# A change to a kernel

A Trainium2 kernel in raw Bass. Each change is traced through the code before it is run; then its result is given, and at the end why.

## The inputs

The reference program's inputs, by name, type and shape:

~~~text
x: float32 [6250, 128]
src: int32 [106250]
dst: int32 [106250]
edge_attr_128: float32 [106250, 128]
edge_weight: float32 [106250]
L0_gnn_W1: float32 [3, 128, 128]
L0_gnn_b1: float32 [3, 128]
L0_gnn_g1: float32 [3, 128]
L0_gnn_be1: float32 [3, 128]
L0_gnn_W2: float32 [3, 128, 128]
L0_gnn_b2: float32 [3, 128]
L0_gnn_gbn: float32 [2, 128]
L0_gnn_bbn: float32 [2, 128]
L1_gnn_W1: float32 [128, 128]
L1_gnn_b1: float32 [128]
L1_gnn_W2: float32 [128, 128]
L1_gnn_b2: float32 [128]
L2_gnn_W_l: float32 [128, 128]
L2_gnn_b_l: float32 [128]
L2_gnn_W_r: float32 [128, 128]
L2_gnn_gamma: float32 [128]
L2_gnn_beta: float32 [128]
L3_gnn_W_pool: float32 [128, 128]
L3_gnn_b_pool: float32 [128]
L3_gnn_W1_self: float32 [128, 128]
L3_gnn_W1_neigh: float32 [128, 128]
L3_gnn_b1: float32 [128]
L3_gnn_W2_self: float32 [128, 128]
L3_gnn_W2_neigh: float32 [128, 128]
L3_gnn_b2: float32 [128]
~~~

## The kernel

This version passes the check below. Parts that the changes do not touch are left out, as marked.

~~~python
import numpy as np
from contextlib import ExitStack
import concourse.bass as bass
from concourse import mybir
N = 6250
E = 106250
D = 128
GT = 8
G = 2 * -(-E // (2 * 128 * GT))
T = G * GT
EP = T * 128
GE = GT * 128
W = 128
NCOPY = 4
NR = N + 150
BLK = 625
NBLK = N // BLK
TN = 125
TPB = BLK // TN
YW = D + 1
BIG = 3.0e38
MAX_PASS = 4
BN_EPS = 1e-5
NORM_EPS = 1e-12
def build_program(nc, a, out):
    F32, I32, BF16 = mybir.dt.float32, mybir.dt.int32, mybir.dt.bfloat16
    ALU, ACT, AX = mybir.AluOpType, mybir.ActivationFunctionType, mybir.AxisListType
    ctx = ExitStack()
    with ctx:
        def sb(name, shape, dt=F32):
            return ctx.enter_context(nc.sbuf_tensor(name, shape, dt))
        def sem(name):
            return ctx.enter_context(nc.semaphore(name))
        table = nc.dram_tensor("table", [NR, D], F32).ap()
        ysum = [nc.dram_tensor(f"ysum{k}", [NR, YW], F32).ap() for k in range(NCOPY)]
        start_penalty = nc.dram_tensor("start_penalty", [G, GE], F32).ap()
        X = sb("X", [128, N])
        H = sb("H", [128, N + W])
        A = sb("A", [128, N + W])
        B = sb("B", [128, N])
        DEG = sb("DEG", [128, N + W])
        WS = H
        gbuf = [sb(f"gbuf{b}", [128, GT, D]) for b in range(2)]
        sel = [sb(f"sel{b}", [128, GT, W]) for b in range(2)]
        SS = [sb(f"SS{b}", [128, BLK]) for b in range(2)]
        ST = [sb(f"ST{b}", [128, TPB, D]) for b in range(2)]
        src_i = sb("src_i", [128, T + 2 * GT], I32)
# ... lines 48 to 55 left out
        ident = sb("ident", [128, 128])
# ... lines 57 to 65 left out
        cf = sb("cf", [128, 5])
# ... lines 67 to 70 left out
        wt = {n: weights[:, i, :] for i, n in enumerate(wnames)}
        vec = {n: vectors[:, i:i + 1] for i, n in enumerate(vnames)}
# ... lines 73 to 80 left out
        before = B[:, 0:GE].rearrange("p (k e) -> p k e", k=GT)
# ... lines 82 to 102 left out
        PS = ctx.enter_context(nc.psum_tensor("PS", [128, 4096], F32))
        blk_ps = [PS[:, 1024 * b:1024 * b + BLK] for b in range(2)]
        row_ps = [PS[:, 2048 + 1024 * b:2048 + 1024 * b + TPB * 128] for b in range(2)]
# ... lines 106 to 125 left out
        ysum_zeroed = sem("ysum_zeroed")
# ... lines 127 to 131 left out
        pass_clear = sem("pass_clear")
# ... lines 133 to 138 left out
        lin_src = sem("lin_src")
        lin_full = sem("lin_full")
        lin_taken = sem("lin_taken")
        aff_done = sem("aff_done")
# ... lines 143 to 146 left out
        ss_ready = sem("ss_ready")
        ss_kept = sem("ss_kept")
        rows_full = sem("rows_full")
        rows_staged = sem("rows_staged")
# ... lines 151 to 171 left out
        scattered = [sem(f"scattered{k}") for k in range(NCOPY)]
# ... lines 173 to 180 left out
        def cols(i, b):
            return bass.ds(i * (2 * BLK) + b * BLK, BLK)
        def tiles(i, b, ahead=0):
            return bass.ds(i * (2 * GT) + (b + ahead) * GT, GT)
        def bc(col, n):
            return col.to_broadcast([128, n])
        def rows_written(eng, n):
            for b in range(2):
                eng.wait_ge(rows_out[b], 16 * (NBLK // 2) * n)
# ... lines 190 to 206 left out
        def q_sel(q):
            return q * (G + 1) - (1 if q > MAX_PASS else 0)
        def gathered_value(q, i):
            return i * (16 * GT) + 16 * GT * (1 + q * (G // 2))
        def pe_sum(pe, q, extra=None):
# ... lines 212 to 226 left out
        def pe_max(pe, q):
            def weigh(i, b):
                pe.wait_ge(gathered[b], gathered_value(q, i))
                pe.wait_ge(diag_ready, i * 2 + (b + 1))
                pe.wait_ge(scanned, i * 2 + (b + 1))
                for k in range(GT):
                    last = nc.tensor.matmul(msg_ps[b][:, k * 128:(k + 1) * 128], gbuf[b][:, k, :],
                                            diag[:, k, :], start=True, stop=True)
                last.then_inc(msg_full, 1)
            def ends(i, b):
                pe.wait_ge(scanned, i * 2 + (b + 3))
                pe.wait_ge(rev_kept, i * 2 + (b + 1))
                for k in range(GT):
                    last = nc.tensor.transpose(rev_ps[:, k * 128:(k + 1) * 128],
                                               scan[b][:, k * 128:(k + 1) * 128], ident[:, :])
                last.then_inc(rev_full, 1)
                pe.wait_ge(rev_kept, i * 2 + (b + 2))
                pe.wait_ge(sel_ready, q_sel(q) + i * 2 + (b + 1))
                pe.wait_ge(placed, q * G + i * 2 + (b + 1))
                for k in range(GT):
                    last = nc.tensor.matmul(agg_ps[b], scan_rows[:, k, :], sel[b][:, k, :],
                                            start=(k == 0), stop=(k == GT - 1))
                last.then_inc(summed, 1)
            weigh(0, 0)
            with pe.Fori(0, G // 2 - 1) as i:
                weigh(i, 1)
                ends(i, 0)
                weigh(i + 1, 0)
                ends(i, 1)
            weigh(G // 2 - 1, 1)
            ends(G // 2 - 1, 0)
            ends(G // 2 - 1, 1)
            pe.wait_ge(placed, G * (q + 1) + 2)
        def act_max(act):
            def diagonals(i, b):
                act.wait_ge(msg_full, i * 2 + (b + 2))
                for k in range(GT):
                    last = nc.scalar.activation(diag[:, k, :], ident[:, :], ACT.Copy,
                                                scale=ew[:, bass.ds(i * (2 * GT) + (b * GT + k), 1)])
                last.then_inc(diag_ready, 1)
            def keep(i, b):
                act.wait_ge(rev_full, i * 2 + (b + 1))
                act.wait_ge(summed, MAX_PASS * G + i * 2 + (b + 2))
                nc.scalar.activation(scan_rows_flat, rev_ps, ACT.Copy).then_inc(rev_kept, 1)
            diagonals(0, 0)
            with act.Fori(0, G // 2 - 1) as i:
                diagonals(i, 1)
                keep(i, 0)
                diagonals(i + 1, 0)
                keep(i, 1)
            diagonals(G // 2 - 1, 1)
            keep(G // 2 - 1, 0)
            keep(G // 2 - 1, 1)
        def dve_max(dve, q, clears):
            fill_first(dve)
            dve_clear(dve)
            dve.wait_ge(pass_clear, clears)
            with dve.Fori(0, G // 2) as i:
                for b in range(2):
# ... lines 286 to 290 left out
                    nc.vector.tensor_tensor_scan(scan[b], pen[b], msg_ps[b], scan[1 - b][:, GE - 1:GE],
                                                 ALU.add, ALU.max).then_inc(scanned, 1)
                    fill_slots(dve, i, b, 2)
                    build_sel(dve, sel[b], at, is_end).then_inc(sel_ready, 1)
                    dve.wait_ge(summed, q * G + i * 2 + (b + 3))
                    dve.wait_ge(placed, q * G + i * 2 + (b + 2))
                    nc.vector.tensor_tensor(out=A[:, bass.ds(base, W)], in0=A[:, bass.ds(base, W)],
                                            in1=agg_ps[b], op=ALU.add).then_inc(placed, 1)
            dve.wait_ge(placed, 2 + G * (q + 1))
        def sp_max(sp):
            with sp.Fori(0, G // 2) as i:
                for b in range(2):
                    sp.wait_ge(scanned, i * 2 + (b + 1))
                    sp.dma_start(pen[b], start_penalty[bass.ds(i * 2 + b, 1), :].to_broadcast([128, GE])
                                 ).then_inc(pen_in[b], 16)
        def dve_clear(dve, extra=None):
            nc.vector.memset(A[:, :], 0.0).then_inc(pass_clear, 1)
            if extra is not None:
                nc.vector.memset(extra[:, :], 0.0).then_inc(pass_clear, 1)
        def fill_slots(dve, i, b, ahead):
            nc.vector.tensor_copy(idx_slot[b][:, :], src_i[:, tiles(i, b, ahead)]).then_inc(idx_ready, 1)
        def fill_first(dve):
            for b in range(2):
                nc.vector.tensor_copy(idx_slot[b][:, :], src_i[:, b * GT:(b + 1) * GT]).then_inc(idx_ready, 1)
        def build_sel(dve, where, at, scale=None):
            if scale is None:
                return nc.vector.tensor_tensor(
                    out=where[:, :, :], in0=iota[:, :].unsqueeze(1).to_broadcast([128, GT, W]),
                    in1=keyloc[:, at(0, GT)].unsqueeze(2).to_broadcast([128, GT, W]), op=ALU.is_equal)
            for k in range(GT):
                last = nc.vector.tensor_scalar(where[:, k, :], iota[:, :], keyloc[:, at(k, 1)],
                                               scale[:, at(k, 1)], ALU.is_equal, ALU.mult)
            return last
        def dve_sum(dve, q, extra=None, scale=None, extra_cols=None, clears=0):
            def one_group(i, b, ahead):
                g = b + ahead
                at = lambda k, n: bass.ds(i * (2 * GT) + (g * GT + k), n)
                if extra_cols is not None:
                    nc.vector.tensor_copy(col_slot[g % 2][:, :], extra_cols[:, at(0, GT)])
                build_sel(dve, sel[g % 2], at, scale).then_inc(sel_ready, 1)
            fill_first(dve)
            dve_clear(dve, extra)
            one_group(0, 0, 0)
            dve.wait_ge(pass_clear, clears)
            with dve.Fori(0, G // 2) as i:
                for b in range(2):
                    base = dve.value_load(base_i[0:1, bass.ds(i * 2 + b, 1)], min_val=0, max_val=N)
                    one_group(i, b, 1)
                    dve.wait_ge(summed, q * G + i * 2 + (b + 3))
                    fill_slots(dve, i, b, 2)
                    dve.wait_ge(placed, q * G + i * 2 + (b + 2))
                    last = nc.vector.tensor_tensor(out=A[:, bass.ds(base, W)], in0=A[:, bass.ds(base, W)],
                                                   in1=agg_ps[b], op=ALU.add)
                    if extra is not None:
                        last = nc.vector.tensor_tensor(out=extra[:, bass.ds(base, W)],
                                                       in0=extra[:, bass.ds(base, W)],
                                                       in1=extra_ps[b], op=ALU.add)
                    last.then_inc(placed, 1)
            dve.wait_ge(placed, 2 + G * (q + 1))
        def block_matmul(ps, left, src, i, b, start, stop):
            nc.tensor.matmul(ps[:, 0:512], left, src[:, bass.ds(i * (2 * BLK) + b * BLK, 512)],
                             start=start, stop=stop)
            return nc.tensor.matmul(ps[:, 512:BLK], left,
                                    src[:, bass.ds(i * (2 * BLK) + (b * BLK + 512), BLK - 512)],
                                    start=start, stop=stop)
        def pe_linear(pe, n, terms, after_src=None, free=None):
            with pe.Fori(0, NBLK // 2) as i:
                for b in range(2):
                    if after_src is not None:
                        pe.wait_ge(after_src[0], after_src[1] + i * 2 + (b + 1))
                    if free is not None:
                        pe.wait_ge(free[0], free[1])
                    pe.wait_ge(lin_taken, NBLK * n + i * 2 + (b + 1))
                    for j, (w, src) in enumerate(terms):
                        last = block_matmul(blk_ps[b], wt[w], src, i, b, j == 0, j == len(terms) - 1)
                    last.then_inc(lin_full, 1)
            pe.wait_ge(lin_taken, NBLK * (n + 1) + 2)
        def act_linear(act, n, func, bias, dst):
            with act.Fori(0, NBLK // 2) as i:
                for b in range(2):
                    act.wait_ge(lin_full, NBLK * n + i * 2 + (b + 1))
                    nc.scalar.activation(dst[:, cols(i, b)], blk_ps[b], func, bias=vec[bias]).then_inc(lin_taken, 1)
        def act_rows_of(act, r, src, after):
            with act.Fori(0, NBLK // 2) as i:
                for b in range(2):
                    act.wait_ge(after[0], after[1] + i * 2 + (b + 1))
                    act.wait_ge(rows_full, NBLK * r + i * 2 + (b + 1))
                    nc.scalar.activation(SS[b][:, :], src[:, cols(i, b)], ACT.Copy).then_inc(ss_ready, 1)
                    act_row(act, r, i, b)
        def act_affine(act, m, src, dst=None, ss=None):
            act.wait_ge(bn_coef, m + 1)
            def both(i):
                for b in range(2):
                    if ss is not None:
                        act.wait_ge(rows_full, NBLK * ss + i * 2 + (b + 1))
                        act.wait_ge(ss_kept, NBLK * ss + i * 2 + (b + 1))
                    ins = nc.scalar.activation(dst[:, cols(i, b)] if ss is None else SS[b][:, :],
                                               src[:, cols(i, b)], ACT.Relu, bias=cf[:, 4:5], scale=cf[:, 3:4])
                    if ss is None:
                        ins.then_inc(aff_done, 1)
                    else:
                        ins.then_inc(ss_ready, 1)
                        act_row(act, ss, i, b)
            first = 1 if ss == 0 else 0
            if first:
                both(0)
            with act.Fori(first, NBLK // 2) as i:
                both(i)
        def dve_stats(dve, n, s, src):
            with dve.Fori(0, NBLK // 2) as i:
                for b in range(2):
                    dve.wait_ge(lin_taken, NBLK * n + i * 2 + (b + 3))
                    for h, (lo, w) in enumerate(((0, 313), (313, 312))):
                        nc.vector.bn_stats(stats[:, bass.ds(i * 4 + (2 * b + h), 1), :].rearrange("p a s -> p (a s)"),
                                           src[:, bass.ds(i * (2 * BLK) + (b * BLK + lo), w)]
                                           ).then_inc(stats_done, 1)
        def dve_batchnorm(dve, m, gamma, beta):
            dve.wait_ge(stats_done, 2 * NBLK * (m + 1))
            nc.vector.bn_aggr(mv[:, :], stats[:, :, :].rearrange("p a s -> p (a s)")).then_inc(bn_var, 1)
            dve.wait_ge(bn_sd, m + 1)
            link(dve, nc.vector.reciprocal(cf[:, 1:2], cf[:, 0:1]))
            link(dve, nc.vector.tensor_tensor(out=cf[:, 3:4], in0=cf[:, 1:2], in1=vec[gamma], op=ALU.mult))
            link(dve, nc.vector.tensor_tensor(out=cf[:, 2:3], in0=cf[:, 3:4], in1=mv[:, 0:1], op=ALU.mult))
            nc.vector.tensor_tensor(out=cf[:, 4:5], in0=vec[beta], in1=cf[:, 2:3],
                                    op=ALU.subtract).then_inc(bn_coef, 1)
        def act_batchnorm(act, m):
            act.wait_ge(bn_var, m + 1)
            nc.scalar.activation(cf[:, 0:1], mv[:, 1:2], ACT.Sqrt, bias=eps_bn[:, :]).then_inc(bn_sd, 1)
        def pe_rows(pe, r):
            with pe.Fori(0, NBLK // 2) as i:
                for b in range(2):
                    pe.wait_ge(ss_ready, NBLK * r + i * 2 + (b + 1))
                    pe.wait_ge(rows_staged, NBLK * r + i * 2 + (b + 1))
                    for j in range(TPB):
                        last = nc.tensor.transpose(row_ps[b][0:TN, j * 128:(j + 1) * 128],
                                                   SS[b][:, j * TN:(j + 1) * TN], ident[:, :])
                    last.then_inc(rows_full, 1)
            pe.wait_ge(rows_staged, NBLK * (r + 1) + 2)
        def act_row(act, r, i, b):
            act.wait_ge(rows_full, NBLK * r + i * 2 + (b + 3))
            if r or not isinstance(i, int):
                act.wait_ge(rows_out[b], 16 * (NBLK // 2) * r + i * 16)
            nc.scalar.activation(ST[b][0:TN, :, :], row_ps[b][0:TN, :].rearrange("p (j f) -> p j f", j=TPB),
                                 ACT.Copy).then_inc(rows_staged, 1)
        def sp_rows(sp, r, where):
            with sp.Fori(0, NBLK // 2) as i:
                for b in range(2):
                    sp.wait_ge(rows_staged, NBLK * r + i * 2 + (b + 3))
                    sp.dma_start(where[cols(i, b), :].rearrange("(j p) f -> p j f", p=TN),
                                 ST[b][0:TN, :, :]).then_inc(rows_out[b], 16)
        def dve_center(dve, n, term, after=None):
            with dve.Fori(0, NBLK // 2) as i:
                for b in range(2):
                    if after is not None:
                        dve.wait_ge(after[0], after[1] + i * 2 + (b + 1))
                    nc.vector.tensor_tensor(out=X[:, cols(i, b)], in0=X[:, cols(i, b)],
                                            in1=term[:, cols(i, b)], op=ALU.add).then_inc(added, 1)
            with dve.Fori(0, NBLK // 2) as i:
                for b in range(2):
                    dve.wait_ge(mean_full, NBLK * n + i * 2 + (b + 1))
                    nc.vector.tensor_tensor(out=X[:, cols(i, b)], in0=X[:, cols(i, b)],
                                            in1=blk_ps[b], op=ALU.subtract).then_inc(centered, 1)
        def pe_center(pe, n):
            with pe.Fori(0, NBLK // 2) as i:
                for b in range(2):
                    pe.wait_ge(added, NBLK * n + i * 2 + (b + 1))
                    pe.wait_ge(centered, NBLK * n + i * 2 + (b + 1))
                    block_matmul(blk_ps[b], mean_m[:, :], X, i, b, True, True).then_inc(mean_full, 1)
            pe.wait_ge(centered, NBLK * (n + 1) + 2)
        def act_norm(act, n, src, sq, eps, after, keep=None, rows=None):
            with act.Fori(0, NBLK // 2) as i:
                for b in range(2):
                    act.wait_ge(after[0], after[1] + i * 2 + (b + 1))
                    nc.scalar.activation(sq[:, cols(i, b)], src[:, cols(i, b)], ACT.Square).then_inc(sq_ready, 1)
            with act.Fori(0, NBLK // 2) as i:
                for b in range(2):
                    act.wait_ge(norm_full, NBLK * n + i * 2 + (b + 1))
                    nc.scalar.activation(sq[:, cols(i, b)], blk_ps[b], ACT.Sqrt, bias=eps).then_inc(sd_ready, 1)
            if rows is not None:
                with act.Fori(0, NBLK // 2) as i:
                    for b in range(2):
                        act.wait_ge(ss_ready, NBLK * rows + i * 2 + (b + 1))
                        if keep is not None:
                            nc.scalar.activation(keep[:, cols(i, b)], SS[b][:, :], ACT.Copy).then_inc(ss_kept, 1)
                        act_row(act, rows, i, b)
        def pe_norm(pe, n, sq, left):
            with pe.Fori(0, NBLK // 2) as i:
                for b in range(2):
                    pe.wait_ge(sq_ready, NBLK * n + i * 2 + (b + 1))
                    pe.wait_ge(sd_ready, NBLK * n + i * 2 + (b + 1))
                    block_matmul(blk_ps[b], left[:, :], sq, i, b, True, True).then_inc(norm_full, 1)
            pe.wait_ge(sd_ready, NBLK * (n + 1) + 2)
        def dve_norm(dve, n, src, sq, floor=None, relu=False, dst=None, rows=None, kept=None):
            with dve.Fori(0, NBLK // 2) as i:
                for b in range(2):
# ... lines 486 to 495 left out
                    if rows is not None:
                        dve.wait_ge(rows_full, NBLK * rows + i * 2 + (b + 1))
                        if kept is not None:
                            dve.wait_ge(ss_kept, kept + i * 2 + (b + 1))
                    to = SS[b][:, :] if rows is not None else dst[:, cols(i, b)]
                    if relu:
                        ins = nc.vector.scalar_tensor_tensor(out=to, in0=src[:, cols(i, b)], scalar=0.0, in1=r,
                                                             op0=ALU.max, op1=ALU.mult)
                    else:
                        ins = nc.vector.tensor_tensor(out=to, in0=src[:, cols(i, b)], in1=r, op=ALU.mult)
                    ins.then_inc(ss_ready if rows is not None else scaled, 1)
            if rows is not None:
                dve.wait_ge(ss_ready, NBLK * (rows + 1))
        def dve_times(dve, dst, other, op, tell, after=None):
            with dve.Fori(0, NBLK // 2) as i:
                for b in range(2):
                    if after is not None:
                        dve.wait_ge(after[0], after[1] + i * 2 + (b + 1))
                    nc.vector.tensor_tensor(out=dst[:, cols(i, b)], in0=dst[:, cols(i, b)],
                                            in1=other[:, cols(i, b)], op=op).then_inc(tell, 1)
        def dve_keep(dve, r):
            with dve.Fori(0, NBLK // 2) as i:
                for b in range(2):
                    dve.wait_ge(ss_ready, NBLK * r + i * 2 + (b + 1))
                    nc.vector.tensor_copy(H[:, cols(i, b)], SS[b][:, :]).then_inc(ss_kept, 1)
        chained = [0]
        def link(dve, ins):
            chained[0] += 1
            ins.then_inc(dve_chain, 1)
            dve.wait_ge(dve_chain, chained[0])
        def dve_scatter(dve):
# ... lines 527 to 558 left out
        def pe_scatter(pe):
            def key_rows(b):
                for k in range(GT):
                    last = nc.tensor.matmul(keyrow_ps[:, k * 128:(k + 1) * 128], bc(col_slot[b][:, k:k + 1], 128),
                                            ident[:, :], start=True, stop=True)
                last.then_inc(kr_full, 1)
# ... lines 565 to 567 left out
            with pe.Fori(0, G // 2) as i:
                for b in range(2):
# ... lines 570 to 581 left out
                    for k in range(GT):
                        last = nc.tensor.matmul(v_ps[:, k, 0:YW], mcount[:, k, :], xwin[b], start=True, stop=True)
                    last.then_inc(v_full, 1)
            pe.wait_ge(v_kept, G + 1)
        def act_scatter(act):
            PER_COPY = 16 * GT // NCOPY
            def one_group(i, b):
                act.wait_ge(m_full, i * 2 + (b + 3))
                act.wait_ge(v_full, i * 2 + (b + 2))
                nc.scalar.activation(mcount, m_ps.rearrange("p (k e) -> p k e", k=GT), ACT.Copy).then_inc(m_kept, 1)
                act.wait_ge(v_full, i * 2 + (b + 3))
                if not isinstance(i, int):
                    for c in range(NCOPY):
                        act.wait_ge(scattered[c], i * (2 * PER_COPY) + PER_COPY * (b - 1))
                nc.scalar.activation(summed_rows[b], v_ps[:, :, 0:YW], ACT.Copy).then_inc(v_kept, 1)
            for b in range(2):
                one_group(0, b)
            with act.Fori(1, G // 2) as i:
                for b in range(2):
                    one_group(i, b)
        def pool_scatter(pool):
            added_to = [pool.alloc_register(f"added_to{c}") for c in range(NCOPY)]
            for c in range(NCOPY):
                pool.reg_mov(added_to[c], 16)
            def one_group(i, b):
                pool.wait_ge(row_idx, i * 2 + (b + 1))
                pool.wait_ge(v_kept, i * 2 + (b + 2))
                for k in range(GT):
                    c = k % NCOPY
                    if k >= NCOPY or b or not isinstance(i, int):
                        pool.wait_ge(scattered[c], pool.snap(added_to[c], min_val=16, max_val=16 * T))
                        pool.reg_add(added_to[c], added_to[c], 16)
                    nc.gpsimd.indirect_dma_start(
                        out=ysum[c], out_offset=bass.IndirectOffsetOnAxis(ap=idx_slot[b][:, k:k + 1], axis=0),
                        in_=summed_rows[b][:, k, :], in_offset=None, compute_op=ALU.add,
                    ).then_inc(scattered[c], 16)
            for b in range(2):
                one_group(0, b)
# ... lines 620 to 622 left out
        def sp_scatter(sp):
            with sp.Fori(0, G // 2) as i:
                for b in range(2):
                    base = sp.value_load(base_i[0:1, bass.ds(i * 2 + b, 1)], min_val=0, max_val=N)
                    sp.wait_ge(v_full, i * 2 + (b + 1))
                    sp.dma_start(xwin[b][:, 0:D], table[bass.ds(base, W), :]).then_inc(xwin_in[b], 16)
        def sp_readback(sp):
            sp.wait_ge(v_kept, G + 1)
            for c in range(NCOPY):
                sp.wait_ge(scattered[c], 16 * T // NCOPY)
            with sp.Fori(0, NBLK // 2) as i:
                for b in range(2):
                    sp.wait_ge(parts_used, i * 2 + (b + 1))
                    for k in range(NCOPY):
                        sp.dma_start(parts[b][:, k * TPB * YW:(k + 1) * TPB * YW].rearrange("p (j f) -> p j f", j=TPB),
                                     ysum[k][cols(i, b), :].rearrange("(j p) f -> p j f", p=TN)
                                     ).then_inc(parts_in[b], 16)
# ... lines 640 to 656 left out
        def pe_readback(pe):
            with pe.Fori(0, NBLK // 2) as i:
                for b in range(2):
                    pe.wait_ge(y_chain, i * 6 + (3 * b + 3))
                    pe.wait_ge(yT_kept, i * 2 + (b + 1))
                    for j in range(TPB):
                        last = nc.tensor.transpose(PS[:, 1024 * b + 128 * j:1024 * b + 128 * j + TN],
                                                   yrow[b][0:TN, j, :], ident[0:TN, 0:TN])
                    last.then_inc(yT_full, 1)
            pe.wait_ge(yT_kept, NBLK + 2)
        def act_readback(act):
            with act.Fori(0, NBLK // 2) as i:
                for b in range(2):
                    act.wait_ge(yT_full, i * 2 + (b + 3))
                    nc.scalar.activation(A[:, cols(i, b)].rearrange("p (j n) -> p j n", j=TPB),
                                         PS[:, 1024 * b:1024 * b + 128 * TPB].rearrange("p (j n) -> p j n", j=TPB)
                                         [:, :, 0:TN], ACT.Copy).then_inc(yT_kept, 1)
        def pool_general(pool, n, source):
            slots = pool.alloc_register(f"general_slots{n}")
            pool.reg_mov(slots, 3 * T * n + 3)
            with pool.Fori(0, T // 2) as i:
                for b in range(2):
                    pool.wait_ge(general_slots, pool.snap(slots, min_val=3, max_val=21 * T))
                    pool.reg_add(slots, slots, 3)
                    nc.gpsimd.indirect_dma_start(
                        out=gbuf[b][:, 0, :], out_offset=None, in_=source,
                        in_offset=bass.IndirectOffsetOnAxis(ap=idx_slot[b][:, 0:1], axis=0),
                    ).then_inc(gathered[b], 16)
        def pe_general(pe, n):
            with pe.Fori(0, T // 2) as i:
                for b in range(2):
                    pe.wait_ge(gathered[b], 16 * (T // 2) * n + i * 16 + 16)
                    nc.tensor.matmul(agg_ps[b], gbuf[b][:, 0, :], sel[b][:, 0, :], start=True, stop=True)
                    nc.tensor.matmul(extra_ps[b], bc(col_slot[b][:, 0:1], 128), ident[:, :],
                                     start=True, stop=True).then_inc(general_full, 1)
            pe.wait_ge(general_used, T * (n + 1))
        def dve_general(dve, n, keys, index, scale=None, extra=None, extra_cols=None, maximum=False):
            nc.vector.memset(A[:, :], -BIG if maximum else 0.0)
            if extra is not None:
                nc.vector.memset(extra[:, :], 0.0)
            dve.drain()
            with dve.Fori(0, T // 2) as i:
                for b in range(2):
                    t = bass.ds(i * 2 + b, 1)
                    nc.vector.tensor_copy(idx_slot[b][:, 0:1], index[:, t]).then_inc(general_slots, 1)
                    nc.vector.tensor_scalar(sel[b][:, 0, :], ident[:, :], ones[:, 0:1] if scale is None
                                            else scale[:, t], None, ALU.mult).then_inc(general_slots, 1)
                    nc.vector.tensor_copy(col_slot[b][:, 0:1], ones[:, 0:1] if extra_cols is None
                                          else extra_cols[:, t]).then_inc(general_slots, 1)
                    dve.wait_ge(general_full, T * n + i * 2 + (b + 1))
                    nc.vector.tensor_copy(tick[:, 3:4], tick[:, 2:3])
                    with dve.Fori(0, 128) as e:
                        key = dve.value_load(keys[0:1, bass.ds(i * 256 + e + b * 128, 1)], min_val=0, max_val=N)
                        col = bass.ds(key, 1)
                        nc.vector.tensor_tensor(out=A[:, col], in0=A[:, col], in1=agg_ps[b][:, bass.ds(e, 1)],
                                                op=ALU.max if maximum else ALU.add)
                        if extra is not None:
                            nc.vector.tensor_tensor(out=extra[:, col], in0=extra[:, col],
                                                    in1=extra_ps[b][:, bass.ds(e, 1)], op=ALU.add)
                        dve.drain()
                    dve.sem_inc(general_used, 1)
            if maximum:
                nc.vector.scalar_tensor_tensor(out=A[:, :], in0=A[:, :], scalar=-0.9 * BIG, in1=A[:, :],
                                               op0=ALU.is_gt, op1=ALU.mult)
                dve.drain()
        def either(eng, usual, general):
            with eng.If(flag[eng] == 0):
                usual()
            with eng.Else():
                general()
        def load_flag(eng):
            eng.wait_ge(flag_ready, 1)
            flag[eng] = eng.snap(eng.value_load(flag_i[0:1, 0:1], min_val=0, max_val=1))
        flag = {}
        @block.sync
        def _(sp):
            for dst, src in ((src_i[:, :], a["src_t"]), (ew[:, :], a["ew_t"]), (X[:, :], a["x_t"]), (weights[:, :, :], a["weights"]),
                             (vectors[:, :], a["vectors"]), (dst_i, a["dst_t"]), (next_i, a["dst_next_t"]),
                             (row_i, a["dst_rows"]), (prev_i, a["dst_prev_rows"]),
                             (key_i, a["src_key_t"])):
                sp.dma_start(dst, src).then_inc(loaded, 16)
            sp.wait_ge(setup_done, 1)
            sp.dma_start(start_penalty, row_pen).then_inc(pen_out, 16)
            sp.dma_start(table[N:NR, :].rearrange("(p r) f -> p (r f)", p=75), H[0:75, 0:2 * D]).then_inc(pen_out, 16)
            for k in range(NCOPY):
                zeroed = ysum[k].rearrange("a b -> (a b)").rearrange("(p c) -> p c", p=128)
                for c in range(5):
                    w = NR * YW // (128 * 5)
                    sp.dma_start(zeroed[:, c * w:(c + 1) * w], H[:, 0:w]).then_inc(ysum_zeroed, 16)
            sp.wait_ge(pen_out, 32)
            sp.wait_ge(ysum_zeroed, 16 * 5 * NCOPY)
            load_flag(sp)
            sp_rows(sp, 0, table)
            sp_rows(sp, 1, table)
            sp_rows(sp, 2, table)
            rows_written(sp, 3)
            with sp.If(flag[sp] == 0):
                sp_scatter(sp)
                sp_readback(sp)
            sp_rows(sp, 3, table)
            sp_rows(sp, 4, table)
            sp_rows(sp, 5, table)
            with sp.If(flag[sp] == 0):
                sp_max(sp)
            sp_rows(sp, 6, table)
            sp_rows(sp, 7, out)
            rows_written(sp, 8)
        @block.gpsimd
        def _(pool):
            nc.gpsimd.memset(ident[:, :], 1.0).then_inc(const_ready, 1)
            nc.gpsimd.memset(earlier[:, :], 1.0).then_inc(const_ready, 1)
            nc.gpsimd.iota(iota[:, :], pattern=[[1, W]], base=0, channel_multiplier=0,
                           allow_small_or_imprecise_dtypes=True).then_inc(const_ready, 1)
            nc.gpsimd.iota(trash[:, :], pattern=[[0, 1]], base=NR - 128, channel_multiplier=1,
                           allow_small_or_imprecise_dtypes=True).then_inc(const_ready, 1)
            pool.wait_ge(const_ready, 4)
            nc.gpsimd.affine_select(out=ident[:, :], in_=ident[:, :], compare_op=ALU.is_equal, fill=0.0, base=0,
                                    pattern=[[-1, 128]], channel_multiplier=1).then_inc(const_ready, 1)
            nc.gpsimd.affine_select(out=earlier[:, :], in_=earlier[:, :], compare_op=ALU.is_gt, fill=0.0, base=0,
                                    pattern=[[-1, 128]], channel_multiplier=1).then_inc(const_ready, 1)
            load_flag(pool)
            either(pool, lambda: pool_gather(pool, 0, a["x"]), lambda: pool_general(pool, 0, a["x"]))
            for q in (1, 2):
                rows_written(pool, q)
                either(pool, lambda: pool_gather(pool, q, table), lambda: pool_general(pool, q, table))
            rows_written(pool, 3)
            pool.wait_ge(ysum_zeroed, 16 * 5 * NCOPY)
            either(pool, lambda: pool_scatter(pool), lambda: pool_general(pool, 3, table))
            for q, r in ((3, 4), (4, 6), (5, 7)):
                rows_written(pool, r)
                either(pool, lambda: pool_gather(pool, q, table), lambda: pool_general(pool, q + 1, table))
        @block.scalar
        def _(act):
            act.wait_ge(pen_out, 32)
            act.wait_ge(ysum_zeroed, 16 * 5 * NCOPY)
            load_flag(act)
            for m in range(3):
                act_linear(act, 2 * m, ACT.Identity, f"L0_b1_{m}", dst=B)
                act_batchnorm(act, 2 * m)
                act_affine(act, 2 * m, B, dst=A)
                act_linear(act, 2 * m + 1, ACT.Identity, f"L0_b2_{m}", dst=B)
                if m < 2:
                    act_batchnorm(act, 2 * m + 1)
                    act_affine(act, 2 * m + 1, B, ss=m)
            act_norm(act, 0, B, A, zero_c[:, :], (lin_taken, 5 * NBLK + 2))
            act_norm(act, 1, X, A, eps_bn[:, :], (centered, 2), keep=X, rows=2)
            with act.If(flag[act] == 0):
                act_scatter(act)
                act_readback(act)
            act_linear(act, 6, ACT.Relu, "L1_b1", dst=B)
            act_linear(act, 7, ACT.Identity, "L1_b2", dst=A)
            act_norm(act, 2, X, B, eps_bn[:, :], (centered, NBLK + 2), keep=X, rows=3)
            act_linear(act, 8, ACT.Identity, "L2_b_l", dst=B)
            act_batchnorm(act, 5)
            act_affine(act, 5, B, dst=A)
            act_norm(act, 3, X, B, eps_bn[:, :], (centered, 2 * NBLK + 2), keep=X, rows=4)
            act_linear(act, 9, ACT.Relu, "L3_b_pool", dst=B)
            act_rows_of(act, 5, B, (lin_taken, 9 * NBLK + 2))
            with act.If(flag[act] == 0):
                act_max(act)
            act_linear(act, 10, ACT.Identity, "L3_b1", dst=B)
            act_norm(act, 4, B, A, zero_c[:, :], (lin_taken, 10 * NBLK + 2), keep=B, rows=6)
            act_linear(act, 11, ACT.Relu, "L3_b2", dst=A)
            act_norm(act, 5, X, B, eps_bn[:, :], (centered, 3 * NBLK + 2), rows=7)
        @block.vector
        def _(dve):
# ... lines 823 to 870 left out
            clears = 0
            for m in range(3):
                if m:
                    dve_keep(dve, m - 1)
                extra = DEG if m == 0 else None
                clears += 2 if m == 0 else 1
                either(dve, lambda: dve_sum(dve, m, extra=extra, clears=clears),
                       lambda: dve_general(dve, m, a["dst_flat"], src_i, extra=extra))
                if m == 0:
                    link(dve, nc.vector.tensor_scalar(DEG[:, :], DEG[:, :], 1.0, None, ALU.max))
                    link(dve, nc.vector.reciprocal(DEG[:, :], DEG[:, :]))
                dve_times(dve, A, X if m == 0 else H, ALU.add, lin_src)
                dve_stats(dve, 2 * m, 2 * m, B)
                dve_batchnorm(dve, 2 * m, f"L0_g1_{m}", f"L0_be1_{m}")
                if m < 2:
                    dve_stats(dve, 2 * m + 1, 2 * m + 1, B)
                    dve_batchnorm(dve, 2 * m + 1, f"L0_gbn_{m}", f"L0_bbn_{m}")
            dve_norm(dve, 0, B, A, floor=NORM_EPS, dst=B)
# ... lines 889 to 928 left out
        def _(pe):
            pe.wait_ge(const_ready, 6)
            pe.wait_ge(loaded, 16 * 10)
            pe.wait_ge(lohi_done, 1)
            nc.tensor.transpose(PS[0:G, 0:128], least, ident[:, :])
            nc.tensor.transpose(PS[0:G, 128:256], most, ident[:, :]).then_inc(lohi_ps, 1)
            pe.wait_ge(lohi_done, 2)
            nc.tensor.matmul(PS[:, 512:512 + G], lohi[0:G, 0:1].to_broadcast([G, 128]), ident[0:G, 0:G],
                             start=True, stop=True).then_inc(base_ps, 1)
            pe.wait_ge(lohi_done, 3)
            nc.tensor.matmul(PS[0:1, 1024:1025], lohi[0:G, 3:4], ones[0:G, 0:1],
                             start=True, stop=True).then_inc(flag_ps, 1)
            load_flag(pe)
            for m in range(3):
                either(pe, lambda: pe_sum(pe, m, extra="degree" if m == 0 else None), lambda: pe_general(pe, m))
                pe_linear(pe, 2 * m, [(f"L0_W1_{m}", A)], after_src=(lin_src, m * NBLK))
                pe_linear(pe, 2 * m + 1, [(f"L0_W2_{m}", A)], after_src=(aff_done, m * NBLK))
                if m < 2:
                    pe_rows(pe, m)
            pe_norm(pe, 0, A, ones)
            pe_center(pe, 0)
            pe_norm(pe, 1, A, mean_m)
            pe_rows(pe, 2)
            with pe.If(flag[pe] == 0):
                pe_scatter(pe)
                pe_readback(pe)
            with pe.Else():
                pe_general(pe, 3)
            pe_linear(pe, 6, [("L1_W1", A)], after_src=(yT_kept, 2))
            pe_linear(pe, 7, [("L1_W2", B)], after_src=(lin_taken, 6 * NBLK + 2))
            pe_center(pe, 1)
            pe_norm(pe, 2, B, mean_m)
            pe_rows(pe, 3)
            either(pe, lambda: pe_sum(pe, 3, extra="weight"), lambda: pe_general(pe, 4))
            pe_linear(pe, 8, [("L2_W_l", A), ("L2_W_r", X)], after_src=(lin_src, 3 * NBLK))
            pe_center(pe, 2)
            pe_norm(pe, 3, B, mean_m)
            pe_rows(pe, 4)
            pe_linear(pe, 9, [("L3_W_pool", X)], after_src=(ss_kept, 4 * NBLK + 2))
            pe_rows(pe, 5)
            either(pe, lambda: pe_max(pe, MAX_PASS), lambda: pe_general(pe, 5))
            pe_linear(pe, 10, [("L3_W1_self", X), ("L3_W1_neigh", A)], after_src=(lin_src, 5 * NBLK))
            pe_norm(pe, 4, A, ones)
            pe_rows(pe, 6)
            either(pe, lambda: pe_sum(pe, 5), lambda: pe_general(pe, 6))
            pe_linear(pe, 11, [("L3_W2_self", B), ("L3_W2_neigh", A)], after_src=(lin_src, 6 * NBLK))
            pe_center(pe, 3)
            pe_norm(pe, 5, B, mean_m)
            pe_rows(pe, 7)
WEIGHTS = {
# ... lines 979 to 986 left out
VECTORS = {
# ... lines 988 to 993 left out
def kernel(**inputs):
    import concourse.bacc as bacc
    from concourse.bass_utils import run_bass_kernel_spmd
    def edges(x, tiles, pad):
        flat = np.full(tiles * 128, pad, x.dtype)
        flat[:x.size] = x
        return np.ascontiguousarray(flat.reshape(tiles, 128).T)
    x, dst = np.asarray(inputs["x"]), np.asarray(inputs["dst"])
# ... lines 1002 to 1022 left out
    handles = {n: nc.dram_tensor(f"in_{n}", v.shape, mybir.dt.from_np(v.dtype), kind="ExternalInput").ap()
               for n, v in arrays.items()}
    out = nc.dram_tensor("out", (N, D), mybir.dt.float32, kind="ExternalOutput").ap()
# ... lines 1026 to 1028 left out
~~~

## The check

Each version is built for the chip and then run in the instruction-level simulator with its race detector on. The run must end, and the outputs must be finite and agree with the reference within bounds. A version can fail by a data race, a semaphore race, a deadlock, NaN or inf, wrong values, a read of memory that it has not written, or a refusal by the build. The simulator fills memory that was never written with NaN and refuses most reads of bytes that still belong to an earlier tile. The race detector takes semaphore waits and drains, with what follows from them, as order. Queue order serves between TensorE's matmuls and transposes, except in the row-tile case below; on another engine it does not order a compute instruction's write after an earlier compute instruction's read, whatever the distance. It also counts as data races, when nothing orders them, two engines on one PSUM bank and 32-partition quadrant, reads included; two matmuls from different row tiles of one tiling mode into one bank and quadrant; and two Pool instructions in which different Q7 cores both read or both write the same 16 partitions, the cores being counted from each operand's start partition. A wait on an engine's compute instruction covers its earlier compute instructions. Most reads of SBUF or PSUM bytes last written under another tensor's name are refused, padding included.

## Change 1, to the kernel above

~~~diff
--- before.py
+++ after.py
@@ -303,8 +303,12 @@
                     sp.wait_ge(scanned, i * 2 + (b + 1))
                     sp.dma_start(pen[b], start_penalty[bass.ds(i * 2 + b, 1), :].to_broadcast([128, GE])
                                  ).then_inc(pen_in[b], 16)
-        def dve_clear(dve, extra=None):
-            nc.vector.memset(A[:, :], 0.0).then_inc(pass_clear, 1)
+        def dve_clear(dve, extra=None, start=None):
+            if start is None:
+                nc.vector.memset(A[:, :], 0.0).then_inc(pass_clear, 1)
+            else:
+                nc.vector.tensor_copy(A[:, 0:N], start[:, 0:N])
+                nc.vector.memset(A[:, N:N + W], 0.0).then_inc(pass_clear, 1)
             if extra is not None:
                 nc.vector.memset(extra[:, :], 0.0).then_inc(pass_clear, 1)
         def fill_slots(dve, i, b, ahead):
@@ -321,7 +325,7 @@
                 last = nc.vector.tensor_scalar(where[:, k, :], iota[:, :], keyloc[:, at(k, 1)],
                                                scale[:, at(k, 1)], ALU.is_equal, ALU.mult)
             return last
-        def dve_sum(dve, q, extra=None, scale=None, extra_cols=None, clears=0):
+        def dve_sum(dve, q, extra=None, scale=None, extra_cols=None, clears=0, start=None):
             def one_group(i, b, ahead):
                 g = b + ahead
                 at = lambda k, n: bass.ds(i * (2 * GT) + (g * GT + k), n)
@@ -329,7 +333,7 @@
                     nc.vector.tensor_copy(col_slot[g % 2][:, :], extra_cols[:, at(0, GT)])
                 build_sel(dve, sel[g % 2], at, scale).then_inc(sel_ready, 1)
             fill_first(dve)
-            dve_clear(dve, extra)
+            dve_clear(dve, extra, start)
             one_group(0, 0, 0)
             dve.wait_ge(pass_clear, clears)
             with dve.Fori(0, G // 2) as i:
@@ -370,32 +374,49 @@
                 for b in range(2):
                     act.wait_ge(lin_full, NBLK * n + i * 2 + (b + 1))
                     nc.scalar.activation(dst[:, cols(i, b)], blk_ps[b], func, bias=vec[bias]).then_inc(lin_taken, 1)
-        def act_rows_of(act, r, src, after):
-            with act.Fori(0, NBLK // 2) as i:
-                for b in range(2):
-                    act.wait_ge(after[0], after[1] + i * 2 + (b + 1))
-                    act.wait_ge(rows_full, NBLK * r + i * 2 + (b + 1))
-                    nc.scalar.activation(SS[b][:, :], src[:, cols(i, b)], ACT.Copy).then_inc(ss_ready, 1)
-                    act_row(act, r, i, b)
+        def in_pairs(eng, block_of, row_of):
+            block_of(0, 0)
+            block_of(0, 1)
+            row_of(0, 0)
+            block_of(1, 0)
+            row_of(0, 1)
+            with eng.Fori(1, NBLK // 2 - 1) as i:
+                block_of(i, 1)
+                row_of(i, 0)
+                block_of(i + 1, 0)
+                row_of(i, 1)
+            block_of(NBLK // 2 - 1, 1)
+            row_of(NBLK // 2 - 1, 0)
+            row_of(NBLK // 2 - 1, 1)
+        def act_linear_rows(act, n, r, func, bias):
+            def block_of(i, b):
+                act.wait_ge(lin_full, NBLK * n + i * 2 + (b + 1))
+                act.wait_ge(rows_full, NBLK * r + i * 2 + (b + 1))
+                nc.scalar.activation(SS[b][:, :], blk_ps[b], func, bias=vec[bias]).then_inc(ss_ready, 1)
+            in_pairs(act, block_of, lambda i, b: act_row(act, r, i, b))
+            act.sem_inc(lin_taken, NBLK)
+        def pe_linear_rows(pe, n, r, w, src):
+            def block_of(i, b):
+                pe.wait_ge(ss_ready, NBLK * r - 1 + i * 2 + b)
+                block_matmul(blk_ps[b], wt[w], src, i, b, True, True).then_inc(lin_full, 1)
+            def row_of(i, b):
+                pe_row(pe, r, i, b)
+            in_pairs(pe, block_of, row_of)
+            pe.wait_ge(rows_staged, NBLK * (r + 1) + 2)
         def act_affine(act, m, src, dst=None, ss=None):
             act.wait_ge(bn_coef, m + 1)
-            def both(i):
-                for b in range(2):
-                    if ss is not None:
-                        act.wait_ge(rows_full, NBLK * ss + i * 2 + (b + 1))
-                        act.wait_ge(ss_kept, NBLK * ss + i * 2 + (b + 1))
-                    ins = nc.scalar.activation(dst[:, cols(i, b)] if ss is None else SS[b][:, :],
-                                               src[:, cols(i, b)], ACT.Relu, bias=cf[:, 4:5], scale=cf[:, 3:4])
-                    if ss is None:
-                        ins.then_inc(aff_done, 1)
-                    else:
-                        ins.then_inc(ss_ready, 1)
-                        act_row(act, ss, i, b)
-            first = 1 if ss == 0 else 0
-            if first:
-                both(0)
-            with act.Fori(first, NBLK // 2) as i:
-                both(i)
+            if ss is None:
+                with act.Fori(0, NBLK // 2) as i:
+                    for b in range(2):
+                        nc.scalar.activation(dst[:, cols(i, b)], src[:, cols(i, b)], ACT.Relu, bias=cf[:, 4:5],
+                                             scale=cf[:, 3:4]).then_inc(aff_done, 1)
+                return
+            def block_of(i, b):
+                act.wait_ge(rows_full, NBLK * ss + i * 2 + (b + 1))
+                act.wait_ge(ss_kept, NBLK * ss + i * 2 + (b + 1))
+                nc.scalar.activation(SS[b][:, :], src[:, cols(i, b)], ACT.Relu, bias=cf[:, 4:5],
+                                     scale=cf[:, 3:4]).then_inc(ss_ready, 1)
+            in_pairs(act, block_of, lambda i, b: act_row(act, ss, i, b))
         def dve_stats(dve, n, s, src):
             with dve.Fori(0, NBLK // 2) as i:
                 for b in range(2):
@@ -416,19 +437,21 @@
         def act_batchnorm(act, m):
             act.wait_ge(bn_var, m + 1)
             nc.scalar.activation(cf[:, 0:1], mv[:, 1:2], ACT.Sqrt, bias=eps_bn[:, :]).then_inc(bn_sd, 1)
+        def pe_row(pe, r, i, b):
+            pe.wait_ge(ss_ready, NBLK * r + i * 2 + (b + 1))
+            pe.wait_ge(rows_staged, NBLK * r + i * 2 + (b + 1))
+            for j in range(TPB):
+                last = nc.tensor.transpose(row_ps[b][0:TN, j * 128:(j + 1) * 128],
+                                           SS[b][:, j * TN:(j + 1) * TN], ident[:, :])
+            last.then_inc(rows_full, 1)
         def pe_rows(pe, r):
             with pe.Fori(0, NBLK // 2) as i:
                 for b in range(2):
-                    pe.wait_ge(ss_ready, NBLK * r + i * 2 + (b + 1))
-                    pe.wait_ge(rows_staged, NBLK * r + i * 2 + (b + 1))
-                    for j in range(TPB):
-                        last = nc.tensor.transpose(row_ps[b][0:TN, j * 128:(j + 1) * 128],
-                                                   SS[b][:, j * TN:(j + 1) * TN], ident[:, :])
-                    last.then_inc(rows_full, 1)
+                    pe_row(pe, r, i, b)
             pe.wait_ge(rows_staged, NBLK * (r + 1) + 2)
         def act_row(act, r, i, b):
             act.wait_ge(rows_full, NBLK * r + i * 2 + (b + 3))
-            if r or not isinstance(i, int):
+            if r or not isinstance(i, int) or i:
                 act.wait_ge(rows_out[b], 16 * (NBLK // 2) * r + i * 16)
             nc.scalar.activation(ST[b][0:TN, :, :], row_ps[b][0:TN, :].rearrange("p (j f) -> p j f", j=TPB),
                                  ACT.Copy).then_inc(rows_staged, 1)
@@ -604,12 +627,14 @@
             for c in range(NCOPY):
                 pool.reg_mov(added_to[c], 16)
             def one_group(i, b):
+                first = pool.snap(added_to[0], min_val=16, max_val=16 * T)
                 pool.wait_ge(row_idx, i * 2 + (b + 1))
                 pool.wait_ge(v_kept, i * 2 + (b + 2))
                 for k in range(GT):
                     c = k % NCOPY
                     if k >= NCOPY or b or not isinstance(i, int):
-                        pool.wait_ge(scattered[c], pool.snap(added_to[c], min_val=16, max_val=16 * T))
+                        pool.wait_ge(scattered[c], pool.snap(added_to[c], min_val=16, max_val=16 * T)
+                                     if k else first)
                         pool.reg_add(added_to[c], added_to[c], 16)
                     nc.gpsimd.indirect_dma_start(
                         out=ysum[c], out_offset=bass.IndirectOffsetOnAxis(ap=idx_slot[b][:, k:k + 1], axis=0),
@@ -690,8 +715,12 @@
                     nc.tensor.matmul(extra_ps[b], bc(col_slot[b][:, 0:1], 128), ident[:, :],
                                      start=True, stop=True).then_inc(general_full, 1)
             pe.wait_ge(general_used, T * (n + 1))
-        def dve_general(dve, n, keys, index, scale=None, extra=None, extra_cols=None, maximum=False):
+        def dve_general(dve, n, keys, index, scale=None, extra=None, extra_cols=None, maximum=False,
+                        start=None):
             nc.vector.memset(A[:, :], -BIG if maximum else 0.0)
+            if start is not None:
+                dve.drain()
+                nc.vector.tensor_copy(A[:, 0:N], start[:, 0:N])
             if extra is not None:
                 nc.vector.memset(extra[:, :], 0.0)
             dve.drain()
@@ -810,8 +839,7 @@
             act_batchnorm(act, 5)
             act_affine(act, 5, B, dst=A)
             act_norm(act, 3, X, B, eps_bn[:, :], (centered, 2 * NBLK + 2), keep=X, rows=4)
-            act_linear(act, 9, ACT.Relu, "L3_b_pool", dst=B)
-            act_rows_of(act, 5, B, (lin_taken, 9 * NBLK + 2))
+            act_linear_rows(act, 9, 5, ACT.Relu, "L3_b_pool")
             with act.If(flag[act] == 0):
                 act_max(act)
             act_linear(act, 10, ACT.Identity, "L3_b1", dst=B)
@@ -874,12 +902,13 @@
                     dve_keep(dve, m - 1)
                 extra = DEG if m == 0 else None
                 clears += 2 if m == 0 else 1
-                either(dve, lambda: dve_sum(dve, m, extra=extra, clears=clears),
-                       lambda: dve_general(dve, m, a["dst_flat"], src_i, extra=extra))
+                h = H if m else X
+                either(dve, lambda: dve_sum(dve, m, extra=extra, clears=clears, start=h),
+                       lambda: dve_general(dve, m, a["dst_flat"], src_i, extra=extra, start=h))
                 if m == 0:
                     link(dve, nc.vector.tensor_scalar(DEG[:, :], DEG[:, :], 1.0, None, ALU.max))
                     link(dve, nc.vector.reciprocal(DEG[:, :], DEG[:, :]))
-                dve_times(dve, A, X if m == 0 else H, ALU.add, lin_src)
+                dve.sem_inc(lin_src, NBLK)
                 dve_stats(dve, 2 * m, 2 * m, B)
                 dve_batchnorm(dve, 2 * m, f"L0_g1_{m}", f"L0_be1_{m}")
                 if m < 2:
@@ -964,8 +993,8 @@
             pe_center(pe, 2)
             pe_norm(pe, 3, B, mean_m)
             pe_rows(pe, 4)
-            pe_linear(pe, 9, [("L3_W_pool", X)], after_src=(ss_kept, 4 * NBLK + 2))
-            pe_rows(pe, 5)
+            pe.wait_ge(ss_kept, 5 * NBLK + 2)
+            pe_linear_rows(pe, 9, 5, "L3_W_pool", X)
             either(pe, lambda: pe_max(pe, MAX_PASS), lambda: pe_general(pe, 5))
             pe_linear(pe, 10, [("L3_W1_self", X), ("L3_W1_neigh", A)], after_src=(lin_src, 5 * NBLK))
             pe_norm(pe, 4, A, ones)
~~~

### Trace

**Step 1. Hunks in order.**
- `dve_clear`/`dve_sum` gain `start`. With it, a `tensor_copy` fills A[:, 0:N] from `start` and a memset zeroes A[:, N:N+W]; only the memset increments `pass_clear`.
- `in_pairs` is new. `act_linear_rows` and `pe_linear_rows` replace linear 9 plus `act_rows_of`. They touch SS, `blk_ps`, `lin_full`, `ss_ready`, `rows_full` and `lin_taken`.
- `act_affine` with `ss` now goes through `in_pairs`.
- `pe_row` is split out of `pe_rows`; `act_row` also waits when `i` is a nonzero integer.
- `pool_scatter` takes the snap of `added_to[0]` earlier.
- `dve_general` gains `start`, with a drain.
- The main blocks use these: `dve.sem_inc(lin_src, NBLK)` replaces `dve_times`, and PE waits `ss_kept` at 52.

**Step 2. Sizes.** G = 2·52 = 104, T = 832, NBLK = 10, NBLK//2 = 5. Let block j = 2i+b. The order of `in_pairs` is block 0, 1, row 0, block 2, row 1; the loop i = 1..3 gives block 3, row 2, block 4, row 3, up to block 8, row 7; the tail gives block 9, row 8, row 9. All ten appear once. The last column slice is 5625..6249, inside N.

**Step 3. Can `act_affine` with `ss` overwrite SS too soon, or deadlock?** Rows are signalled from a base of 2, since `act_row` waits for `rows_full` at 10r+j+3. Block j waits for 10r+j+1, so transpose j-2 is done. Block 2 needs 3, reached by row 0's transpose, which needs only `ss_ready` 1 and the base of `rows_staged`. The `ss_kept` wait for block 2 is 3, which keep 0 gives. Block 9 needs 10, given by transpose 7 and keep 7. DVE reaches `dve_keep` after its batchnorm and runs alongside. No cycle appears.

**Step 4. Is ST still free in `act_row`?** For r = 0, i = 0 no wait is needed. At the tail i = 4, `rows_out[b]` must reach 64, which is four stores in that slot. The added `or i` keeps this wait. It closes.

**Step 5. Linear 9 on PE and ACT.** `ss_ready` has base 0. PE block j waits 49+j: block 0 at 49, block 2 at 51, block 9 at 58. ACT's read of block j-2 raises `ss_ready` to 50+(j-1) = 49+j, so `blk_ps[b]` is free exactly then. For blocks 0 and 1, `pe_norm(3)` ended on `sd_ready` 42, covering the older ACT reads.

`blk_ps` uses banks 0–1 and 2–3; `row_ps` uses 4–5 and 6–7, so a row transpose does not meet a block read. Row j waits `rows_staged` at 51+j; row 2 waits for 53, given by ACT row 0, which comes before ACT block 2. At the end row 9 waits 60, given by row 7. It drains.

**Step 6. Is X complete for linear 9, and SS free of the keep reads?** Keeps for r = 0..4 bring `ss_kept` to 2+50 = 52, which `pe.wait_ge(ss_kept, 5 * NBLK + 2)` requires. ACT's first write to SS waits `lin_full` 91, which follows that PE wait, so the write after ACT's own keep reads is ordered.

**Step 7. Can `lin_taken` signal too soon?** `act.sem_inc(lin_taken, NBLK)` stands after the activations; the Trainium skill's PSUM page warns that a sequencer increment need not mean completion. However, PE first waits `rows_staged` 62, on activations issued after every block read. The count goes from 92 to 102, and linear 10 then waits 101, 102, 103. Its third wait needs a linear 10 activation. The numbers agree.

**Step 8. `dve.sem_inc(lin_src, NBLK)`.** The same question arises for A. `dve_sum` ends on `dve.wait_ge(placed, 2 + G * (q + 1))`, and the general path drains after every column. A is complete before the increment; the count stays 10 per pass.

**Step 9. Who writes `start` before the new read?** For m = 0 it is X, loaded by DMA. The early DVE lines are left out, so its `loaded` wait cannot be seen; `fill_first` reads `src_i`, under the same semaphore, in the passing code too.

For m = 1 it is H. The writer is `nc.vector.tensor_copy(H[:, cols(i, b)], SS[b][:, :]).then_inc(ss_kept, 1)` in `dve_keep(0)`. Formerly H was read by `dve_times`, after the `placed` wait that covers those copies. Now the order on DVE is:
- keep 8 writes H[:, 5000:5625] and keep 9 writes H[:, 5625:6250];
- the `If` on the flag;
- `fill_first`, two copies into `idx_slot`, no wait;
- `nc.vector.tensor_copy(A[:, 0:N], start[:, 0:N])`.

Do the waits inside `dve_keep` cover part of it? Its wait for block 9 is `ss_ready` 10. ACT's block 9 waited `ss_kept` 10, which is keep 7. So keeps 0–7 are ordered before the read and keeps 8 and 9 are not. Nothing on DVE waits for `ss_kept` 12, and `either` adds no wait. The pass_clear wait comes after the read.

**Step 10. Does queue order close it?** The VectorE page of the Trainium skill says the pipeline flush does not make a same-engine read after a write safe. It also says one intervening VectorE operation removed the stale reads measured; here two small copies intervene, so the chip may well give correct data. The check, however, takes waits and drains as order, and grants queue order only to TensorE. The read of columns 5000..6249 has neither. The general branch differs: its added `dve.drain()` stands before the copy.

**Step 11. Remaining places.** The count of `pass_clear` stays 2 for m = 0 and 1 after. The unsignalled copy into A is covered by the tail memset's increment. A's earlier PE readers are covered, since `dve_stats` waited for all of `lin_taken`. In the visible part of `pool_scatter`, `first` equals `added_to[0]` at k = 0 (32 for group 0, b = 1), because no add precedes it. Operands are fp32 SBUF to SBUF, legal on VectorE.

**Step 12. Weighing.** Counts, banks and loop order hold. The one unclosed place is H at m = 1, and again at m = 2: the moved read of H lost the `placed` wait that stood before `dve_times`. It is met on every run of the usual branch. The doubt is whether the detector accepts a read two instructions after a write on one VectorE queue. The forecast is a data race on H between `dve_keep` and the copy in `dve_clear`.

Verdict before the run: it fails with a data race (chance of passing: 35 in 100).

### Result

The version failed with a data race.

~~~text
RaceCondition: Single-core race (core 0)
READ(H) without proper synchronization with prior op WRITE(H) which is DVE instruction #509, but this READ is only synchronized with DVE instructions through #508.
Prior Instruction I-3330 : DVE TensorCopy out=[dt.float32@H_set:R[DVE_tmp_3335][[6378, 128], [1, 625]]] in=[dt.float32@SS0_set:[[625, 128], [1, 625]]]  update:S[ss_kept]++1
Current Instruction I-3353 : DVE TensorCopy out=[dt.float32@A_set:[[6378, 128], [1, 6250]]] in=[dt.float32@H_set:[[6378, 128], [1, 6250]]] 
~~~

## Trying a fix

Step 9 found it: DVE write #509, from `SS0`, fits keep 8 of `dve_keep`; coverage through #508 fits keep 7. Keep 9 is equally open. A wait for `ss_kept` at 2 + 10(r+1) inside `dve_keep` serves both m = 1 and m = 2.

~~~diff
--- before.py
+++ after.py
@@ -542,4 +542,5 @@
                     dve.wait_ge(ss_ready, NBLK * r + i * 2 + (b + 1))
                     nc.vector.tensor_copy(H[:, cols(i, b)], SS[b][:, :]).then_inc(ss_kept, 1)
+            dve.wait_ge(ss_kept, NBLK * (r + 1) + 2)
         chained = [0]
         def link(dve, ins):
~~~

After the loop, counts 12 and 22 are reached only when keep 9 of that pass has finished, so both moved reads of H are ordered. The waited increments come from DVE copies already issued, so no cycle arises. The base of 2 rests on left-out lines, but the old `pe_linear` wait needs it. The remaining risk is a later fault in the interleaved linear 9 that the first race hid. Chance of passing: 85 in 100.

The patched version passed the check.

The run confirms that the wait closes both moved reads of H and that no later fault was hidden on the path the check ran; the patched version was not run on a chip. It cures the fault and keeps the whole change. It also holds `fill_first` until the last keep copy is done, which no operand of `fill_first` needs. On the general branch, which already drains before its copy, the wait is spare. The printed code shows no other place to mend.

## Why change 1 failed

The deciding rule is the check's: waits and drains order VectorE, queue order does not. In the passing kernel `dve_times` read H after `dve.wait_ge(placed, 2 + G * (q + 1))`, which covers earlier VectorE instructions. The Trainium skill's VectorE page does not accept a flush as safety, yet one intervening operation removed the measured staleness; harm on a chip is unsettled and not run.

The trace in hindsight. The forecast was right, and step 9 decided it. Steps 5 to 7 hold when recounted: the waits of linear 9, `ss_kept` 52, and `lin_taken` from 92 to 102. The doubt in step 12, whether the detector accepts queue order a few copies later, is settled: it does not, even for keep 8, which keep 9 and two copies follow before the read. Step 12 counts one short there: the read is the third instruction after keep 9, not the second. Step 9's view of X at m = 0 rested on left-out lines. The trace named no second fault, and the run of the patched version showed none.

To carry over. When a change moves a read on VectorE, or on another engine whose queue order the check does not count, ahead of a wait it used to follow, recount which of that engine's own last writes the remaining waits and drains reach; a chain through another engine with two buffers may stop short of the last two.
